# A change to a kernel

A Trainium2 kernel in raw Bass. Each change is traced through the code before it is run; then its result is given, and at the end why.

## The inputs

The reference program's inputs, by name, type and shape:

~~~text
L0_attn_x: float32 [2, 1024, 128]
L0_attn_Wq: float32 [128, 128]
L0_attn_bq: float32 [128]
L0_attn_Wk: float32 [128, 128]
L0_attn_bk: float32 [128]
L0_attn_Wv: float32 [128, 128]
L0_attn_bv: float32 [128]
L0_attn_Wa: float32 [16, 128]
L0_attn_ba: float32 [16]
L0_attn_Wb: float32 [16, 128]
L0_attn_bb: float32 [16]
L0_attn_conv_q: float32 [128, 1, 4]
L0_attn_conv_k: float32 [128, 1, 4]
L0_attn_conv_v: float32 [128, 1, 4]
L0_attn_Wo: float32 [128, 128]
L0_attn_bo: float32 [128]
L0_ffn_w_gate: float32 [352, 128]
L0_ffn_w_up: float32 [352, 128]
L0_ffn_w_down: float32 [128, 352]
L1_attn_Wqkv: float32 [128, 384]
L1_attn_bqkv: float32 [384]
L1_attn_Wproj: float32 [128, 128]
L1_attn_bproj: float32 [128]
L1_ffn_gate_w: float32 [128, 8]
L1_ffn_sh_gate: float32 [128, 256]
L1_ffn_sh_up: float32 [128, 256]
L1_ffn_sh_down: float32 [256, 128]
L1_ffn_rt_gate: float32 [8, 128, 256]
L1_ffn_rt_up: float32 [8, 128, 256]
L1_ffn_rt_down: float32 [8, 256, 128]
~~~

## The kernel

This version passes the check below. Parts that the changes do not touch are left out, as marked.

~~~python
import concourse.bass as bass
from concourse import mybir
from contextlib import ExitStack
F32 = mybir.dt.float32
BF16 = mybir.dt.bfloat16
I32 = mybir.dt.int32
ALU = mybir.AluOpType
ACT = mybir.ActivationFunctionType
AX = mybir.AxisListType
BATCH, SEQ, D = 2, 1024, 128
TOKENS = BATCH * SEQ
P = 128
TILES = TOKENS // P
# ... lines 14 to 30 left out
class Kernel:
    def __init__(self, nc, ctx):
        self.nc, self.ctx, self.stage = nc, ctx, 0
        self.x = self.sb("residual", [P, TILES, D])
        self.ident = self.sb("ident", [P, P])
# ... lines 36 to 40 left out
    def sb(self, name, shape, dt=F32, ctx=None):
        return (ctx or self.ctx).enter_context(self.nc.sbuf_tensor(name, shape, dt))
# ... lines 43 to 49 left out
    def in_stage(self, stage, *args):
        self.stage_sems = []
        stage(self, *args)
        self.nc.clear_and_free_semaphores(self.stage_sems)
        self.nc.all_engine_barrier()
        self.stage_sems = None
LN_STEPS = 7
class Norm:
    def __init__(self, k, tag, ctx, xn=None):
# ... lines 59 to 65 left out
        self.xn = xn if xn is not None else k.sb(f"xn{tag}", [P, TILES, D], ctx=ctx)
# ... lines 67 to 70 left out
    def on_vector_stats(self, ch):
# ... lines 72 to 81 left out
        nc.vector.tensor_scalar(self.var[:, :], tmp[:, 4, :], 1.0 / D, LN_EPS, ALU.mult, ALU.add).then_inc(self.s_var, 1)
# ... lines 83 to 88 left out
    def on_vector_apply(self, dve):
        dve.wait_ge(self.s_rstd, 1)
        for t in range(TILES):
            self.nc.vector.tensor_scalar(self.xn[:, t, :], self.k.x[:, t, :], self.mean[:, t:t + 1],
                                         self.rstd[:, t:t + 1], ALU.subtract, ALU.mult).then_inc(self.s_xn, 1)
class Quant:
# ... lines 95 to 99 left out
        self.xs = k.sb(f"q_xs{tag}", [P, width], ctx=ctx)
# ... lines 101 to 107 left out
    def on_vector(self, ch, src, slot, s_y):
        nc, xs, magic = self.nc, self.xs[:, :], self.magic[:, slot, :]
# ... lines 110 to 121 left out
def prepare(k, x_in, w_gate, w_up, w_down):
    nc = k.nc
    with ExitStack() as ctx:
# ... lines 125 to 132 left out
        with nc.Block() as block:
            @block.sync
            def _(sp):
                sp.dma_start(raw[:, 6 * D:], w_down).then_inc(s_w, 16)
                for m, w in enumerate((w_gate, w_up)):
                    sp.dma_start(raw[:, (3 * m) * D:(3 * m + 2) * D].rearrange("p (t c) -> p t c", t=2),
                                 w[0:2 * P, :].rearrange("(t p) c -> p t c", p=P)).then_inc(s_w, 16)
                    sp.dma_start(raw[0:FF - 2 * P, (3 * m + 2) * D:(3 * m + 3) * D], w[2 * P:FF, :]).then_inc(s_w, 16)
                sp.dma_start(k.x[:, :, :], x_in.rearrange("b (t p) c -> p (b t) c", p=P)).then_inc(s_x, 16)
                sp.wait_ge(s_x, 16)
            @block.gpsimd
            def _(pool):
                nc.gpsimd.memset(k.ident[:, :], 0.0).then_inc(k.s_ident, 1)
                pool.wait_ge(k.s_ident, 1)
                nc.gpsimd.affine_select(out=k.ident[:, :], in_=k.ident[:, :], compare_op=ALU.not_equal, fill=1.0,
                                        base=0, pattern=[[-1, P]], channel_multiplier=1).then_inc(k.s_ident, 1)
                pool.wait_ge(s_dve, Quant.STEPS + 1)
                q.on_gpsimd_round(0).then_inc(s_round, 1)
                pool.wait_ge(s_round, 1)
                q.on_gpsimd_scale(quantised[:, :], 0).then_inc(s_wq, 1)
            @block.vector
            def _(dve):
                ch = Chain(dve, s_dve)
                for m in range(2):
                    ins = nc.vector.memset(raw[FF - 2 * P:P, (3 * m + 2) * D:(3 * m + 3) * D], 0.0)
                ch.link(ins)
                dve.wait_ge(s_w, 5 * 16)
                q.on_vector(ch, raw[:, :], 0, s_y)
            @block.tensor
            def _(pe):
                pe.wait_ge(k.s_ident, 2)
                pe.wait_ge(s_wq, 1)
                for m in range(2):
                    for t, (o, n) in enumerate(KT):
                        nc.tensor.transpose(tp[:, m, o:o + n], quantised[0:n, (3 * m + t) * D:(3 * m + t + 1) * D],
                                            k.ident[0:n, 0:n])
                for t, (o, n) in enumerate(KT):
                    ins = nc.tensor.transpose(tp[0:n, 2, t * D:(t + 1) * D], quantised[:, 6 * D + o:6 * D + o + n],
                                              k.ident[:, :])
                ins.then_inc(s_tp, 1)
            @block.scalar
            def _(act):
                act.wait_ge(s_tp, 1)
                for m in range(2):
                    nc.scalar.copy(k.gu_wT[:, m * FF:(m + 1) * FF], tp[:, m, 0:FF])
                nc.scalar.copy(k.down_wT[:, 0:2, :].rearrange("p t c -> p (t c)"), tp[:, 2, 0:2 * D])
                nc.scalar.copy(k.down_wT[0:KT[2][1], 2, :], tp[0:KT[2][1], 2, 2 * D:3 * D])
def fp4_ffn(k, tag):
# ... lines 181 to 183 left out
    with ExitStack() as ctx:
# ... lines 185 to 194 left out
                def _(dve):
                    ch = Chain(dve, s_dve)
                    ln.on_vector_stats(ch)
                    ln.on_vector_apply(dve)
                    for h in range(2):
                        dve.wait_ge(ln.s_xn, (h + 1) * HALF)
                        q.on_vector(ch, ln.xn[:, h * HALF:(h + 1) * HALF, :].rearrange("p t c -> p (t c)"), h, None)
                    assert ch.n == LN_STEPS + 2 * Quant.STEPS
                @block.gpsimd
                def _(pool):
                    ln.on_gpsimd(pool)
                    for h in range(2):
                        pool.wait_ge(s_dve, LN_STEPS + (h + 1) * Quant.STEPS)
                        q.on_gpsimd_round(h).then_inc(s_round, 1)
                        pool.wait_ge(s_round, h + 1)
                        q.on_gpsimd_scale(xq[:, h * HALF:(h + 1) * HALF, :].rearrange("p t c -> p (t c)"), h).then_inc(s_xq, 1)
                @block.tensor
                def _(pe):
                    for h in range(2):
                        pe.wait_ge(s_xq, h + 1)
                        for t in range(h * HALF, (h + 1) * HALF):
                            ins = nc.tensor.transpose(tp[:, t // 4, (t % 4) * P:(t % 4 + 1) * P], xq[:, t, :], k.ident[:, :])
                            if t % 4 == 3:
                                ins.then_inc(s_tp, 1)
                @block.scalar
                def _(act):
                    for g in range(4):
                        act.wait_ge(s_tp, g + 1)
                        nc.scalar.copy(xqT[:, g * 4 * P:(g + 1) * 4 * P], tp[:, g, :])
        with ExitStack() as inner:
# ... lines 225 to 234 left out
            s_gu, s_silu, s_h, s_dve, s_round, s_hq, s_tp, s_hqT, s_yd, s_res = (k.sem(f"{n}{tag}") for n in names)
            PER = Quant.STEPS + 1
            with nc.Block() as block:
                @block.tensor
                def _(pe):
# ... lines 240 to 257 left out
                    for j in range(PAIRS):
# ... lines 259 to 264 left out
                        if j >= 1:
                            pe.wait_ge(s_res, j)
                        project()
                @block.scalar
                def _(act):
                    for j in range(PAIRS):
                        act.wait_ge(s_gu, j + 1)
                        if j >= 1:
                            act.wait_ge(s_h, j)
                        nc.scalar.activation(silu[:, :, :], gu[:, :, 0, 0:FF], ACT.Silu).then_inc(s_silu, 1)
                        act.wait_ge(s_tp, j + 1)
                        if j >= 1:
                            act.wait_ge(s_yd, j)
                        nc.scalar.copy(hqT[:, :, 0:2, :].rearrange("p s t c -> p s (t c)"), tp[:, :, 0:2 * P])
                        nc.scalar.copy(hqT[0:KT[2][1], :, 2, :], tp[0:KT[2][1], :, 2 * P:3 * P]).then_inc(s_hqT, 1)
                @block.vector
                def _(dve):
                    ch = Chain(dve, s_dve)
                    def residual(j):
                        dve.wait_ge(s_yd, j + 1)
                        xs = k.x[:, 2 * j:2 * j + 2, :].rearrange("p t c -> p (t c)")
                        nc.vector.scalar_tensor_tensor(xs, y[:, 0:2 * D], 0.5, xs, ALU.mult, ALU.add).then_inc(s_res, 1)
                    for j in range(PAIRS):
                        dve.wait_ge(s_silu, j + 1)
                        nc.vector.tensor_tensor(h[:, :, :], silu[:, :, :], gu[:, :, 1, 0:FF], ALU.mult).then_inc(s_h, 1)
# ... lines 290 to 297 left out
                def _(pool):
                    for j in range(PAIRS):
                        pool.wait_ge(s_dve, (j + 1) * Quant.STEPS)
                        q.on_gpsimd_round(j % 2).then_inc(s_round, 1)
                        pool.wait_ge(s_round, j + 1)
                        if j >= 1:
                            pool.wait_ge(s_tp, j)
                        q.on_gpsimd_scale(hq[:, :, :].rearrange("p s c -> p (s c)"), j % 2).then_inc(s_hq, 1)
# ... lines 306 to 310 left out
        def _(sp):
            sp.dma_start(out.rearrange("b (t p) c -> p (b t) c", p=P), k.x[:, :, :]).then_inc(s_out, 16)
            sp.wait_ge(s_out, 16)
HEADS = 16
DH = D // HEADS
# ... lines 316 to 319 left out
BANK = 512
NORM_EPS = 1e-6
def transposed_norm(k, tag, xnT, xn=None):
# ... lines 323 to 329 left out
            def _(dve):
                ln.on_vector_stats(Chain(dve, s_dve))
                ln.on_vector_apply(dve)
            @block.gpsimd
            def _(pool):
                ln.on_gpsimd(pool)
            @block.tensor
            def _(pe):
                for t in range(TILES):
                    pe.wait_ge(ln.s_xn, t + 1)
                    ins = nc.tensor.transpose(tp[:, t // 4, (t % 4) * P:(t % 4 + 1) * P], ln.xn[:, t, :], k.ident[:, :])
                    if t % 4 == 3:
                        ins.then_inc(s_tp, 1)
            @block.scalar
            def _(act):
                for g in range(4):
                    act.wait_ge(s_tp, g + 1)
                    nc.scalar.copy(xnT[:, g * 4 * P:(g + 1) * 4 * P], tp[:, g, :])
def delta_constants(k, ctx):
# ... lines 349 to 355 left out
    with nc.Block() as block:
        @block.gpsimd
        def _(pool):
            nc.gpsimd.memset(k.ones[:, :], 1.0).then_inc(s_m, 1)
            nc.gpsimd.memset(k.place[:, :, :], 0.0).then_inc(s_m, 1)
            pool.wait_ge(s_m, 2)
            m3 = lambda t: t[:, :].rearrange("p (h d) -> p h d", d=DH)
            nc.gpsimd.affine_select(out=m3(k.same_head), in_=m3(k.ones), compare_op=ALU.is_ge, fill=0.0, base=0,
                                    pattern=[[-DH, HEADS], [0, DH]], channel_multiplier=1).then_inc(s_m, 1)
            pool.wait_ge(s_m, 3)
            nc.gpsimd.affine_select(out=m3(k.same_head), in_=m3(k.same_head), compare_op=ALU.is_ge, fill=0.0,
                                    base=DH - 1, pattern=[[DH, HEADS], [0, DH]], channel_multiplier=-1).then_inc(s_m, 1)
        @block.vector
        def _(dve):
            dve.wait_ge(k.s_ident, 2)
            dve.wait_ge(s_m, 4)
            nc.vector.tensor_reduce(k.channel[:, :], k.ident[:, :].rearrange("p (h e) -> p e h", e=DH), AX.X,
                                    ALU.add).then_inc(s_v, 1)
            dve.wait_ge(s_v, 1)
            for e in range(DH):
                nc.vector.tensor_scalar(k.pick[:, e, :], k.same_head[:, :], k.channel[:, e:e + 1], None, ALU.mult)
                col = lambda t: t.rearrange("p (h d) -> p h d", d=DH)[:, :, e]
                nc.vector.tensor_copy(col(k.place[:, e, :]), col(k.same_head[:, :]))
# ... lines 379 to 421 left out
def delta_inputs(k, ctx, xnT, wT, gT, gwide, bias, taps, qT, kT, decay, nab, bv):
# ... lines 423 to 426 left out
    with ExitStack() as inner:
# ... lines 428 to 438 left out
        s_sel, s_inv, s_back = k.sem("s_sel"), k.sem("s_inv"), k.sem("s_back")
# ... lines 440 to 442 left out
        with nc.Block() as block:
            @block.gpsimd
            def _(pool):
                nc.gpsimd.memset(pad[:, :, :, 0:LEAD], 0.0)
                nc.gpsimd.memset(pad[:, :, :, LEAD + SEQ:PAD], 0.0).then_inc(s_pad, 1)
                nc.gpsimd.tensor_copy(from_row[:, :, :], k.ident[0:NN, 0:NN].unsqueeze(2).to_broadcast([NN, NN, P]))
                nc.gpsimd.memset(to_row[:, :, :], 0.0).then_inc(s_sel, 1)
                pool.wait_ge(s_sel, 1)
                nc.gpsimd.memset(to_row[:, :, :].rearrange("p a b -> p (a b)")[:, ::NN + 1], 1.0).then_inc(s_sel, 1)
                for m in range(2):
                    nc.gpsimd.tensor_copy(gwide[:, m, :].rearrange("p (h d) -> p h d", d=DH),
                                          gT[:, m, :].unsqueeze(2).to_broadcast([P, HEADS, DH])).then_inc(s_g, 1)
            @block.tensor
            def _(pe):
# ... lines 457 to 478 left out
                for n in range(NN):
                    if n >= 4:
                        pe.wait_ge(s_fin, n - 3)
                    nc.tensor.matmul(ps2[:, n % 4, :], from_row[:, n, :], norm[:, 1, :],
                                     start=True, stop=True).then_inc(s_back, 1)
# ... lines 484 to 507 left out
            def _(dve):
# ... lines 509 to 529 left out
                for n in range(NN):
                    m, c = n // NB, n % NB
                    dve.wait_ge(s_back, n + 1)
                    at = slice(c * BANK, (c + 1) * BANK)
                    nc.vector.tensor_tensor((qT, kT)[m][:, at], act_out[:, m, at], ps2[:, n % 4, :],
                                            ALU.mult).then_inc(s_fin, 1)
# ... lines 536 to 550 left out
            def _(pe):
                for n in range(NB * DH):
                    c, e = n // DH, n % DH
                    if n >= 8:
                        pe.wait_ge(s_ev[n % 2], (n - 8) // 2 + 1)
                    nc.tensor.matmul(ps[:, n % 8, :], k.pick[:, e, :], kT[:, c * BANK:(c + 1) * BANK],
                                     start=True, stop=True).then_inc(s_mm, 1)
            @block.scalar
            def _(act):
                for n in range(0, NB * DH, 2):
                    act.wait_ge(s_mm, n + 1)
                    nc.scalar.copy(target(n), source(n)).then_inc(s_ev[0], 1)
            @block.vector
            def _(dve):
                for n in range(1, NB * DH, 2):
                    dve.wait_ge(s_mm, n + 1)
                    nc.vector.tensor_copy(target(n), source(n)).then_inc(s_ev[1], 1)
def delta_scan(k, hist, decay, nab, bv, v3):
    nc = k.nc
    WIDE = NC * DH
    with ExitStack() as ctx:
# ... lines 572 to 581 left out
        spread = lambda ap: ap.unsqueeze(2).to_broadcast([P, NC, DH])
        def at(ap, t):
            return v3(ap)[:, :, t]
        def before(kind, t):
            return start[:, kind, :] if t == 0 else hist[:, kind, t - 1, :]
        with nc.Block() as block:
            @block.gpsimd
            def _(pool):
                nc.gpsimd.memset(start[:, 0, :], 0.0).then_inc(s_init, 1)
                nc.gpsimd.tensor_copy(by_chunk(start[:, 1, :]), k.channel[:, :].unsqueeze(1).to_broadcast([P, NC, DH])
                                      ).then_inc(s_init, 1)
                pool.wait_ge(s_init, 2)
                for t in range(CHUNK):
                    wait(pool, s_state1, t)
                    nc.gpsimd.tensor_tensor(by_chunk(decayed[:, 1, :]), by_chunk(before(1, t)), spread(at(decay[:, :], t)),
                                            ALU.mult).then_inc(s_dec1, 1)
                    wait(pool, s_state0, t)
                    nc.gpsimd.tensor_tensor(by_chunk(decayed[:, 0, :]), by_chunk(before(0, t)), spread(at(decay[:, :], t)),
                                            ALU.mult).then_inc(s_dec0, 1)
                    pool.wait_ge(s_wt1, t + 1)
                    nc.gpsimd.tensor_tensor(by_chunk(outer[:, 1, :]), spread(wt[:, 1, :]), by_chunk(hist[:, 0, t, :]),
                                            ALU.mult).then_inc(s_outer1, 1)
# ... lines 604 to 607 left out
            def _(dve):
                dve.wait_ge(s_init, 2)
                for t in range(CHUNK):
                    key = hist[:, 0, t, :]
                    wait(dve, s_state0, t)
                    nc.vector.tensor_tensor(prod[:, 0, :], before(0, t), key, ALU.mult).then_inc(s_prod, 1)
                    wait(dve, s_state1, t)
                    nc.vector.tensor_tensor(prod[:, 1, :], before(1, t), key, ALU.mult).then_inc(s_prod, 1)
# ... lines 616 to 618 left out
                    nc.vector.tensor_tensor(wt[:, 1, :], sk[:, 1, :], at(nab[:, :], t), ALU.mult).then_inc(s_wt1, 1)
                    nc.vector.tensor_reduce(sk[:, 0, :], by_chunk(prod[:, 0, :]), AX.X, ALU.add).then_inc(s_sk, 1)
                    dve.wait_ge(s_sk, 2 * t + 2)
                    nc.vector.tensor_tensor(wt[:, 0, :], sk[:, 0, :], at(nab[:, :], t), ALU.mult).then_inc(s_wt0, 1)
# ... lines 623 to 625 left out
                    nc.vector.tensor_tensor(by_chunk(outer[:, 0, :]), spread(wt[:, 0, :]), by_chunk(key),
                                            ALU.mult).then_inc(s_outer0, 1)
# ... lines 628 to 631 left out
def delta_starts(k, hist, qT, z):
    nc = k.nc
    LAST = CHUNK - 1
    with ExitStack() as ctx:
        fin = k.sb("fin", [P, 2, 4, BATCH, P], ctx=ctx)
        R = k.sb("R", [P, 2, BATCH, P], ctx=ctx)
        S = k.sb("S", [P, 2, BATCH, P], ctx=ctx)
        psR = k.ps("psR", [P, BATCH, BANK], ctx=ctx)
        psS = k.ps("psS", [P, 2, BANK // P, P], ctx=ctx)
        s_fin, s_chain, s_R, s_T, s_S, s_z, s_zero = (
            k.sem(n) for n in ("s_fin2", "s_chain", "s_R", "s_T", "s_S", "s_z", "s_Rzero"))
        s_fin = [s_fin, k.sem("s_fin3")]
        ends = hist[:, :, LAST, :].rearrange("p k (b n e) -> p k b n e", b=BATCH, e=DH)
        def spread(kind, c):
            return (fin[:, kind, c % 4].rearrange("p b (h e) -> p b h e", e=DH),
                    ends[:, kind, :, c, :].unsqueeze(2).to_broadcast([P, BATCH, HEADS, DH]))
        with nc.Block() as block:
            @block.gpsimd
            def _(pool):
                nc.gpsimd.memset(R[:, 0, :, :], 0.0).then_inc(s_R, BATCH)
                for c in range(CHUNKS - 1):
                    if c >= 4:
                        pool.wait_ge(s_chain, BATCH * (c - 3))
                    nc.gpsimd.tensor_copy(*spread(0, c)).then_inc(s_fin[0], 1)
            @block.tensor
            def _(pe):
                def wide(kind, c, b):
                    return fin[:, kind, c % 4, b, :]
                def z_of(c):
# ... lines 661 to 664 left out
                    ins.then_inc(s_z, 1)
                for c in range(CHUNKS):
# ... lines 667 to 669 left out
                    for b in range(BATCH):
                        pe.wait_ge(s_R, BATCH * c + b + 1)
                        if c < CHUNKS - 1:
                            nc.tensor.matmul(psR[:, b, 0:P], wide(0, c, b), k.ident[:, :], start=True, stop=False)
                            nc.tensor.matmul(psR[:, b, 0:P], wide(1, c, b), R[:, c % 2, b, :],
# ... lines 675 to 677 left out
                    for b in range(BATCH):
                        ins = nc.tensor.transpose(psS[:, c % 2, b, :], R[:, c % 2, b, :], k.ident[:, :])
# ... lines 680 to 684 left out
            def _(dve):
                def weigh_own(t):
                    st = hist[:, 0, t, :].rearrange("p (n e) -> p n e", e=DH)
                    qv = qT[:, :].rearrange("p (n t) -> p n t", t=CHUNK)[:, :, t].unsqueeze(2).to_broadcast([P, NC, DH])
                    nc.vector.tensor_tensor(st, st, qv, ALU.mult)
                for c in range(CHUNKS - 1):
                    for b in range(BATCH):
# ... lines 692 to 694 left out
                        nc.vector.tensor_tensor(R[:, (c + 1) % 2, b, :], psR[:, b, 0:P], k.same_head[:, :],
                                                ALU.mult).then_inc(s_R, 1)
# ... lines 697 to 700 left out
            def _(act):
# ... lines 702 to 707 left out
                for c in range(CHUNKS):
# ... lines 709 to 711 left out
                    if c >= 2:
                        act.wait_ge(s_z, c - 1)
                    nc.scalar.copy(S[:, c % 2], psS[:, c % 2, 0:BATCH]).then_inc(s_S, 1)
def delta_out(k, hist, z, v3, oT, woT, bo):
    nc = k.nc
    NB = TOKENS // BANK
    PERB = BANK // CHUNK
    PER_TILE = BANK // P
    with ExitStack() as ctx:
        ps = k.ps("out_ps", [P, NB, BANK], ctx=ctx)
        s_weighed, s_ready, s_o, s_copied, s_y = (k.sem(n) for n in ("s_weighed", "s_ready", "s_o", "s_ocopied", "s_y"))
        rows = hist[:, :, :, :].rearrange("p k t (n e) -> p k n t e", e=DH)
        with nc.Block() as block:
            @block.tensor
            def _(pe):
                def sums(kind, c, start, stop):
                    for e in range(DH):
                        ins = nc.tensor.matmul(ps[:, c, :], k.place[:, e, :], rows[:, kind, c * PERB:(c + 1) * PERB, :, e],
# ... lines 730 to 752 left out
            def _(dve):
                for c in range(NB):
                    at = slice(c * PERB, (c + 1) * PERB)
                    own, other = (hist[:, kind, :, :].rearrange("p t (n e) -> p t n e", e=DH)[:, :, at, :] for kind in range(2))
                    zv = v3(z[:, :])[:, at, :].rearrange("p n t -> p t n").unsqueeze(3).to_broadcast([P, CHUNK, PERB, DH])
                    nc.vector.tensor_tensor(other, other, zv, ALU.mult).then_inc(s_weighed, 1)
# ... lines 759 to 761 left out
                for c in range(NB):
                    dve.wait_ge(s_y, c + 1)
                    xs = k.x[:, PER_TILE * c:PER_TILE * (c + 1), :].rearrange("p t c -> p (t c)")
                    nc.vector.tensor_tensor(xs, xs, z[:, c * BANK:(c + 1) * BANK], ALU.add)
            @block.scalar
            def _(act):
                for c in range(NB):
                    act.wait_ge(s_o, c + 1)
                    nc.scalar.copy(oT[:, c * BANK:(c + 1) * BANK], ps[:, c, :]).then_inc(s_copied, 1)
EXPERTS = 8
# ... lines 772 to 777 stand in the diff
        self.shared_gu = k.sb("m_shared_gu", [P, 2, INNER], ctx=ctx)
        self.shared_down = k.sb("m_shared_down", [P, HALVES, D], ctx=ctx)
        self.gu = k.sb("m_gu", [P, EXPERTS, 2 * INNER], ctx=ctx)
        self.down = k.sb("m_down", [P, EXPERTS, HALVES * D], ctx=ctx)
        self.before = k.sb("m_before", [P, P], ctx=ctx)
        self.ones = k.sb("m_ones", [P, P], ctx=ctx)
# ... lines 784 to 789 stand in the diff
        nc = k.nc
        with nc.Block() as block:
            @block.sync
            def _(sp):
                sp.dma_start(self.router[:, :], w["gate_w"]).then_inc(self.s_w, 16)
                sp.dma_start(self.shared_gu[:, 0, :], w["sh_gate"]).then_inc(self.s_w, 16)
                sp.dma_start(self.shared_gu[:, 1, :], w["sh_up"]).then_inc(self.s_w, 16)
                sp.dma_start(self.shared_down[:, :, :], w["sh_down"].rearrange("(t p) c -> p t c", p=P)).then_inc(self.s_w, 16)
                for m, name in enumerate(("rt_gate", "rt_up")):
                    sp.dma_start(self.gu[:, :, m * INNER:(m + 1) * INNER], w[name].rearrange("e p i -> p e i")).then_inc(self.s_w, 16)
                sp.dma_start(self.down[:, :, :].rearrange("p e (t c) -> p e t c", c=D),
                             w["rt_down"].rearrange("e (t p) c -> p e t c", p=P)).then_inc(self.s_w, 16)
            @block.gpsimd
            def _(pool):
                nc.gpsimd.memset(self.ones[:, :], 1.0).then_inc(self.s_c, 1)
                pool.wait_ge(self.s_c, 1)
                nc.gpsimd.affine_select(out=self.before[:, :], in_=self.ones[:, :], compare_op=ALU.is_gt, fill=0.0,
                                        base=0, pattern=[[1, P]], channel_multiplier=-1)
# ... lines 808 to 813 stand in the diff
        where = k.sb(f"where{tag}", [P, TILES], I32, ctx=ctx)
        which = k.sb(f"which{tag}", [P, SLOTS], I32, ctx=ctx)
        s_scattered = k.sem(f"s_scattered{tag}")
# ... lines 817 to 827 stand in the diff
    with ExitStack() as ctx:
        f = lambda name, shape: k.sb(f"{name}{tag}", shape, ctx=ctx)
        logits = k.ps(f"logits{tag}", [P, BANK], ctx=ctx)
        counts = k.ps(f"counts{tag}", [P, 2, BANK], ctx=ctx)
        top, score, first = f("top", [P, TILES]), f("score", [P, TILES]), f("first", [P, TILES])
# ... lines 833 to 837 left out
        ended = f("ended", [P, SLOTS, EXPERTS])
        spot, owner, owner2 = f("spot", [P, TILES]), f("owner", [P, SLOTS]), f("owner2", [P, SLOTS])
        te = lambda ps: ps[:, 0:TILES * EXPERTS].rearrange("p (t e) -> p t e", e=EXPERTS)
        s_lg, s_top, s_sc, s_hot, s_cnt, s_dve = (k.sem(f"{n}{tag}") for n in ("s_lg", "s_top", "s_sc", "s_hot", "s_cnt", "s_rdve"))
        with nc.Block() as block:
            @block.tensor
            def _(pe):
                pe.wait_ge(moe.s_w, moe.LOADS * 16)
                for t in range(TILES):
                    ins = nc.tensor.matmul(logits[:, t * EXPERTS:(t + 1) * EXPERTS], xnT[:, t * P:(t + 1) * P],
                                           moe.router[:, :], start=True, stop=True)
                ins.then_inc(s_lg, 1)
                pe.wait_ge(s_hot, 1)
                hot = onehot[:, :, :].rearrange("p t e -> p (t e)")
                nc.tensor.matmul(counts[:, 0, 0:TILES * EXPERTS], moe.before[:, :], hot, start=True, stop=True)
                nc.tensor.matmul(counts[:, 1, 0:TILES * EXPERTS], moe.ones[:, :], hot, start=True, stop=True).then_inc(s_cnt, 1)
            @block.scalar
            def _(act):
                act.wait_ge(s_top, 1)
                nc.scalar.activation(score[:, :], top[:, :], ACT.Sigmoid).then_inc(s_sc, 1)
            @block.vector
            def _(dve):
                ch = Chain(dve, s_dve)
                wide = lambda t, shape: t.unsqueeze(2).to_broadcast(shape)
                dve.wait_ge(s_lg, 1)
                nc.vector.tensor_reduce(top[:, :], te(logits), AX.X, ALU.max).then_inc(s_top, 1)
                dve.wait_ge(s_top, 1)
                ch.link(nc.vector.tensor_tensor(eq[:, :, :], te(logits), wide(top[:, :], TE), ALU.is_equal))
                ch.link(nc.vector.tensor_tensor(ordered[:, :, :], eq[:, :, :], moe.falling[:, :].unsqueeze(1).to_broadcast(TE), ALU.mult))
# ... lines 867 to 873 stand in the diff
                for step in (1, 2, 4, 8):
                    src, dst = upto[a], upto[1 - a]
                    ch.mark(nc.vector.tensor_copy(dst[:, 0:step, :], src[:, 0:step, :]))
                    ch.link(nc.vector.tensor_tensor(dst[:, step:, :], src[:, step:, :], src[:, 0:TILES - step, :], ALU.add))
                    a = 1 - a
# ... lines 879 to 881 left out
                ch.link(nc.vector.tensor_tensor(more[:, :, :], wide(total[:, TILES - 1, :], [P, EXPERTS, TILES]),
                                                moe.full[:, :].unsqueeze(1).to_broadcast([P, EXPERTS, TILES]), ALU.is_gt))
                ch.link(nc.vector.tensor_reduce(tiles[0][:, :], more[:, :, :], AX.X, ALU.add))
                for n, step in enumerate((1, 2, 4)):
# ... lines 886 to 888 left out
                ch.mark(nc.vector.tensor_tensor(ended[:, :, :], tiles[3][:, :].unsqueeze(1).to_broadcast([P, SLOTS, EXPERTS]),
                                                wide(moe.slot[:, :], [P, SLOTS, EXPERTS]), ALU.is_le))
                ch.link(nc.vector.tensor_tensor(tiles[4][:, :], tiles[3][:, :], tiles[0][:, :], ALU.subtract))
                ch.mark(nc.vector.tensor_reduce(owner[:, :], ended[:, :, :], AX.X, ALU.add))
                for t in range(TILES):
                    ins = nc.vector.scalar_tensor_tensor(rank[:, t, :], tiles[4][:, :], float(P), rank2[:, t, :], ALU.mult, ALU.add)
                ch.link(ins)
                ch.mark(nc.vector.tensor_scalar(owner2[:, :], owner[:, :], EXPERTS - 1.0, None, ALU.min))
                ch.link(nc.vector.tensor_tensor(picked[:, :, :], rank[:, :, :], onehot[:, :, :], ALU.mult))
                ch.mark(nc.vector.tensor_copy(which[:, :], owner2[:, :]))
                ch.link(nc.vector.tensor_reduce(spot[:, :], picked[:, :, :], AX.X, ALU.add))
                nc.vector.tensor_copy(where[:, :], spot[:, :])
def moe_shared(k, moe, xnT, xs, where, rows_dram, s_scattered, tag):
    nc = k.nc
    NB = TOKENS // BANK
    with ExitStack() as ctx:
# ... lines 905 to 908 left out
        s_gu, s_silu, s_h, s_y, s_res = (k.sem(f"{n}{tag}") for n in ("s_sgu", "s_ssilu", "s_sh", "s_sy", "s_sres"))
        with nc.Block() as block:
            @block.gpsimd
            def _(pool):
                for t in range(TILES):
                    nc.gpsimd.indirect_dma_start(out=rows_dram[:, :],
                                                 out_offset=bass.IndirectOffsetOnAxis(ap=where[:, t:t + 1], axis=0),
                                                 in_=xs[:, t, :], in_offset=None).then_inc(s_scattered, 16)
                pool.wait_ge(s_scattered, 16 * TILES)
            @block.tensor
            def _(pe):
                def down(c):
                    for half in range(HALVES):
                        pe.wait_ge(s_h, HALVES * c + half + 1)
                    if c >= 2:
                        pe.wait_ge(s_res, c - 1)
                    for t in range(BANK // P):
                        for half in range(HALVES):
                            ins = nc.tensor.matmul(y[:, c % 2, t * D:(t + 1) * D], hT[:, half, t * P:(t + 1) * P],
                                                   moe.shared_down[:, half, :], start=(half == 0), stop=(half == HALVES - 1))
                    ins.then_inc(s_y, 1)
                for c in range(NB):
                    for half in range(HALVES):
                        if c >= 1:
                            pe.wait_ge(s_h, HALVES * (c - 1) + half + 1)
                        for m in range(2):
                            ins = nc.tensor.matmul(gu[:, half, m, :], moe.shared_gu[:, m, half * P:(half + 1) * P],
# ... lines 936 to 939 left out
            def _(act):
                for n in range(NB * HALVES):
                    act.wait_ge(s_gu, n + 1)
                    if n >= 2:
                        act.wait_ge(s_h, n - 1)
                    nc.scalar.activation(silu[:, n % 2, :], gu[:, n % 2, 0, :], ACT.Silu).then_inc(s_silu, 1)
            @block.vector
            def _(dve):
                def residual(c):
                    dve.wait_ge(s_y, c + 1)
                    xr = k.x[:, 4 * c:4 * c + 4, :].rearrange("p t c -> p (t c)")
                    nc.vector.scalar_tensor_tensor(xr, y[:, c % 2, :], 0.5, xr, ALU.mult, ALU.add).then_inc(s_res, 1)
                for n in range(NB * HALVES):
                    dve.wait_ge(s_silu, n + 1)
                    if n >= 2:
                        dve.wait_ge(s_y, n // 2)
                    nc.vector.tensor_tensor(hT[:, n % 2, :], silu[:, n % 2, :], gu[:, n % 2, 1, :], ALU.mult).then_inc(s_h, 1)
# ... lines 957 to 968 stand in the diff
        hT = k.sb(f"r_hT{tag}", [P, 2, INNER], ctx=ctx)
        results = k.sb(f"results{tag}", [P, SLOTS, D], ctx=ctx)
        back = k.sb(f"back{tag}", [P, TILES, D], ctx=ctx)
        tpx = k.ps(f"r_tpx{tag}", [P, 2, BANK], ctx=ctx)
        gu = k.ps(f"r_gu{tag}", [P, 2, BANK], ctx=ctx)
        tph = k.ps(f"r_tph{tag}", [P, 2, BANK], ctx=ctx)
        y = k.ps(f"r_y{tag}", [P, 2, BANK], ctx=ctx)
        names = ("s_rowsall", "s_tx", "s_xT", "s_rgu", "s_rsilu", "s_rh", "s_th", "s_hT", "s_ry", "s_rres", "s_stored", "s_backall")
        s_rows, s_tx, s_xT, s_gu, s_silu, s_h, s_th, s_hT, s_y, s_res, s_stored, s_back = (k.sem(f"{n}{tag}") for n in names)
        s_rows = [k.sem(f"s_rows{n}{tag}") for n in range(LOADS)]
        s_back = [k.sem(f"s_back{n}{tag}") for n in range(4)]
        tiled = lambda dram: dram.rearrange("(s p) c -> p s c", p=P)
        with nc.Block() as block:
            @block.sync
# ... lines 983 to 998 stand in the diff
                        pe.wait_ge(s_h, j - 1)
                    e = pe.value_load(which[0:1, j:j + 1], min_val=0, max_val=EXPERTS - 1)
                    nc.tensor.matmul(gu[:, j % 2, :], rowsT[:, j % 2, :], moe.gu[:, bass.ds(e, 1), :],
                                     start=True, stop=True).then_inc(s_gu, 1)
                    return e
                def turn_h(j):
# ... lines 1005 to 1007 left out
                    for t in range(HALVES):
                        ins = nc.tensor.transpose(tph[:, j % 2, t * P:(t + 1) * P], h[:, j % 2, t * P:(t + 1) * P], k.ident[:, :])
                    ins.then_inc(s_th, 1)
                def down(j, e):
                    pe.wait_ge(s_hT, j + 1)
                    if j >= 2:
                        pe.wait_ge(s_res, j - 1)
                    for t in range(HALVES):
                        ins = nc.tensor.matmul(y[:, j % 2, 0:D], hT[:, j % 2, t * P:(t + 1) * P],
                                               moe.down[:, bass.ds(e, 1), t * D:(t + 1) * D], start=(t == 0), stop=(t == HALVES - 1))
# ... lines 1018 to 1021 left out
                for j in range(SLOTS):
                    if j + 1 < SLOTS:
                        owner[j + 1] = gate_up(j + 1)
                    if j + 2 < SLOTS:
# ... lines 1026 to 1029 left out
                down(SLOTS - 1, owner.pop(SLOTS - 1))
            @block.scalar
            def _(act):
                def columns(j):
                    act.wait_ge(s_tx, j + 1)
                    if j >= 2:
                        act.wait_ge(s_gu, j - 1)
                    nc.scalar.copy(rowsT[:, j % 2, :], tpx[:, j % 2, 0:P]).then_inc(s_xT, 1)
# ... lines 1038 to 1044 left out
                for j in range(SLOTS):
# ... lines 1046 to 1049 left out
                    if j + 2 < SLOTS:
# ... lines 1051 to 1053 left out
            def _(dve):
                def result(j):
                    dve.wait_ge(s_y, j + 1)
                    nc.vector.tensor_copy(results[:, j, :], y[:, j % 2, 0:D]).then_inc(s_res, 1)
                for j in range(SLOTS):
                    dve.wait_ge(s_silu, j + 1)
                    if j >= 2:
                        dve.wait_ge(s_th, j - 1)
                    nc.vector.tensor_tensor(h[:, j % 2, :], silu[:, j % 2, :], gu[:, j % 2, INNER:2 * INNER], ALU.mult).then_inc(s_h, 1)
                    if j >= 2:
                        result(j - 2)
# ... lines 1065 to 1095 stand in the diff
PRODUCTS = 6
MAXROW = PRODUCTS * DH
HALFP = P // BATCH
SCALE = float(DH) ** -0.5
MASKED = -1e30
# ... lines 1101 to 1119 left out
MASKS = [[k for k, (j, par) in enumerate(item) if PLACE[j] % 2 == par] for item in ITEMS]
# ... lines 1121 to 1134 left out
def group_with(u):
    return u // NST * len(VALUES) + next(g for g, items in enumerate(VALUES) if u % NST in items)
# ... lines 1137 to 1148 left out
def ring_table():
    order, m = [], 0
# ... lines 1151 to 1156 left out
    place = {x: n for n, x in enumerate(order)}
    return {x: (n % SLOTS_ST, order[n - SLOTS_ST] if n >= SLOTS_ST else None) for x, n in place.items()}
def causal_attention(k, w, parts_dram, tag="_c"):
    nc = k.nc
    NB = TOKENS // BANK
    NQK = 2 * NB
    RING = 4
    ring = ring_table()
    with ExitStack() as ctx:
# ... lines 1166 to 1171 left out
        wide = k.sb("c_wide", [P, 2, D], ctx=ctx)
# ... lines 1173 to 1177 left out
        xnT = k.sb("xnT_c", [P, TOKENS], ctx=ctx)
# ... lines 1179 to 1214 left out
        with nc.Block() as block:
            @block.sync
            def _(sp):
# ... lines 1218 to 1220 left out
                sp.dma_start(wide[:, 0, :], w["bqkv"][2 * D:].rearrange("(a n) -> a n", a=1).to_broadcast([P, D])).then_inc(s_w, 16)
                sp.dma_start(wide[:, 1, :], w["bproj"].rearrange("(a n) -> a n", a=1).to_broadcast([P, D])).then_inc(s_w, 16)
                sp.dma_start(wp[:, :], w["wproj"]).then_inc(s_w, 16)
                for n in range(NQK):
                    c, m = n // 2, n % 2
                    sp.wait_ge(s_lo, n + 1)
                    for s0, part, count in COPIES[m]:
                        src = parts[:, n % RING, part:part + count, :] if count else parts[:, n % RING, part:part + 1, :].to_broadcast([P, 2, BANK])
                        sp.dma_start(parts_dram[m, :, :, s0:s0 + (count or 2), c * BANK:(c + 1) * BANK].rearrange("h d s t -> (h d) s t"),
                                     src).then_inc(s_out[n % RING], 16)
                    if n == 0:
                        sp.wait_ge(s_ones, 1)
                        for b in range(BATCH):
                            o = HALFP * b + MAXROW
                            sp.dma_start(KA[o:o + PARTS, :, :], ones[:, :].unsqueeze(1).to_broadcast([PARTS, HEADS, SEQ])).then_inc(s_fill, 16)
                for r in range(RING):
                    sp.wait_ge(s_out[r], 16 * len(COPIES[r % 2]) * NQK // RING)
                def gather(g):
                    h0, h1 = GROUPS[g]
                    for b in range(BATCH):
                        o, at = HALFP * b, slice(b * SEQ, (b + 1) * SEQ)
                        for m, dst in enumerate((QA, KA)):
# ... lines 1243 to 1260 left out
                rows = outs = 0
                for u in range(-1, HEADS * NST + 1):
                    while rows < rows_due(u):
                        send_rows(rows)
                        if EARLY + rows < len(GROUPS):
                            gather(EARLY + rows)
                        rows += 1
# ... lines 1268 to 1271 left out
            def _(pool):
# ... lines 1273 to 1283 left out
                nc.gpsimd.tensor_copy(sel[:, :, :, :], k.ident[:, :].rearrange("p (h s) -> p s h", s=DH).unsqueeze(3).to_broadcast(
                    [P, DH, HEADS, DH])).then_inc(s_set, 1)
                pool.wait_ge(s_set, 5)
                for n, base in enumerate((0, HALFP, -HALFP)):
                    nc.gpsimd.affine_select(out=shifted[:, n, :], in_=zb[:, :], compare_op=ALU.not_equal, fill=1.0, base=base,
                                            pattern=[[-1, P]], channel_multiplier=1).then_inc(s_set, 1)
                    nc.gpsimd.affine_select(out=shifted[:, 3 + n, :], in_=zb[:, :], compare_op=ALU.is_ge, fill=MASKED, base=base,
                                            pattern=[[-1, P]], channel_multiplier=1).then_inc(s_set, 1)
                pool.wait_ge(s_set, 11)
                for n, t in enumerate((idm, future)):
# ... lines 1294 to 1302 left out
                nc.gpsimd.tensor_tensor(k.x[:, :, :], k.x[:, :, :], wide[:, 1, :].unsqueeze(1).to_broadcast([P, TILES, D]),
# ... lines 1304 to 1320 left out
                def causal(u):
                    _, pieces = pieces_of(u)
                    starts = [pieces[m][3] + P * (PLACE[pieces[m][0]] // 2 - pieces[m][2]) for m in MASKS[u % NST]]
                    if starts:
                        pool.wait_ge(s_pt, u + 1)
                        for n, at in enumerate(starts):
                            diag = PT[:, u % PRING, :, at:at + P]
                            ins = nc.gpsimd.affine_select(out=diag, in_=diag, compare_op=ALU.is_ge, fill=0.0, base=0,
                                                          pattern=[[0, BATCH], [1, P]], channel_multiplier=-1)
                        ins.then_inc(s_mk, 1)
                rows = 0
                for u in range(-1, HEADS * NST):
                    while rows < (HEADS if u >= ENDED else maxima_due(u) // NMX):
                        split(rows)
                        rows += 1
# ... lines 1336 to 1338 left out
            def _(dve):
# ... lines 1340 to 1356 left out
                for g in range(4):
                    dve.wait_ge(s_v, g + 1)
                    b, j0 = g * 4 // QT, g * 4 % QT
                    nc.vector.tensor_tensor(V[:, b, j0:j0 + 4, :, 0:DH], bank[:, g, :].rearrange("p (j h d) -> p j h d", j=4, d=DH),
                                            wide[:, 0, :].rearrange("p (h d) -> p h d", d=DH).unsqueeze(1).to_broadcast([P, 4, HEADS, DH]),
# ... lines 1362 to 1378 left out
                for b in range(BATCH):
                    for par in range(2):
# ... lines 1381 to 1383 left out
                        nc.vector.tensor_tensor(y, y, bank[:, g, :].rearrange("p (n c) -> p n c", c=P), ALU.mult).then_inc(s_yn, 1)
# ... lines 1385 to 1390 left out
            def _(act):
# ... lines 1392 to 1418 left out
                rows = outs = 0
                for u in range(-1, HEADS * NST + 1):
# ... lines 1421 to 1425 left out
                    while rows < rows_due(u):
                        rows_out(rows)
                        rows += 1
# ... lines 1429 to 1432 left out
            def _(pe):
                def turn_tiles(c):
                    for t in range(4 * c, 4 * c + 4):
                        pe.wait_ge(ln.s_xn, t + 1)
                        o = PLACE[t % QT] % HALFQ * P
                        ins = nc.tensor.transpose(bank[:, c, o:o + P], ln.xn[:, t, :], k.ident[:, :])
# ... lines 1439 to 1461 left out
                def group_of(h):
                    return next(g for g, (h0, h1) in enumerate(GROUPS) if h0 <= h < h1)
                def max_item(m):
# ... lines 1465 to 1476 left out
                    for n, (i, spot) in enumerate(blocks):
# ... lines 1478 to 1503 left out
                def value_group(a):
# ... lines 1505 to 1510 left out
                    todo = [(k, u, x) for u in (h * NST + i for i in items) for k, x in enumerate(pieces_of(u)[1])]
# ... lines 1512 to 1517 left out
                maxima = rows = values = 0
                for u in range(-1, HEADS * NST):
# ... lines 1520 to 1524 left out
                    while rows < rows_due(u):
                        max_to_rows(rows)
                        rows += 1
# ... lines 1528 to 1542 left out
                    o = PLACE[t % QT] * P
                    ins = nc.tensor.matmul(bank[:, 4 + t // 4, (t % 4) * D:(t % 4 + 1) * D], YT[:, t // QT, o:o + P],
                                           wp[:, :], start=True, stop=True)
                    if t % 4 == 3:
                        ins.then_inc(s_y, 1)
# ... lines 1548 to 1568 stand in the diff
    import concourse.bacc as bacc
    from concourse.bass_utils import run_bass_kernel_spmd
    d0 = {n[len("L0_attn_"):]: np.asarray(v) for n, v in inputs.items() if n.startswith("L0_attn_")}
    arrays = {"x": d0["x"], "woT": d0["Wo"].T, "bo": d0["bo"].reshape(1, D)}
# ... lines 1573 to 1587 left out
    aps = {n: nc.dram_tensor(f"in_{n}", v.shape, mybir.dt.from_np(v.dtype), kind="ExternalInput").ap()
           for n, v in arrays.items()}
    out = nc.dram_tensor("out", (BATCH, SEQ, D), F32, kind="ExternalOutput").ap()
    build_program(nc, aps, out)
    r = run_bass_kernel_spmd(nc, [{f"in_{n}": v for n, v in arrays.items()}], core_ids=[0])
    return r.results[0]["out"]
~~~

## The check

Each version is built for the chip and then run in the instruction-level simulator with its race detector on. The run must end, and the outputs must be finite and agree with the reference within bounds. A version can fail by a data race, a semaphore race, a deadlock, NaN or inf, wrong values, a read of memory that it has not written, or a refusal by the build. The simulator fills memory that was never written with NaN and refuses most reads of bytes that still belong to an earlier tile.

## Change 1, to the kernel above

~~~diff
--- before.py
+++ after.py
@@ -772,6 +772,7 @@
 INNER = 256
 HALVES = INNER // P
 SLOTS = TILES + EXPERTS
+WIDE_ROW = D + 4
 class Moe:
     def __init__(self, k, ctx):
         self.router = k.sb("m_router", [P, EXPERTS], ctx=ctx)
@@ -784,6 +785,7 @@
         self.falling = k.sb("m_falling", [P, EXPERTS], ctx=ctx)
         self.full = k.sb("m_full", [P, TILES], ctx=ctx)
         self.slot = k.sb("m_slot", [P, SLOTS], ctx=ctx)
+        self.token = k.sb("m_token", [P, TILES], I32, ctx=ctx)
         self.s_w, self.s_c = k.sem("s_mw"), k.sem("s_mc")
         self.LOADS = 7
     def load(self, k, w):
@@ -808,6 +810,7 @@
                 for t, base, step in ((self.falling, EXPERTS, -1), (self.full, 0, P), (self.slot, 0, 1)):
                     nc.gpsimd.iota(t[:, :], pattern=[[step, t.shape[1]]], base=base, channel_multiplier=0,
                                    allow_small_or_imprecise_dtypes=True)
+                nc.gpsimd.iota(self.token[:, :], pattern=[[P, TILES]], base=0, channel_multiplier=1)
 def moe_ffn(k, moe, rows_dram, result_dram, tag):
     nc = k.nc
     with ExitStack() as ctx:
@@ -817,11 +820,11 @@
         with ExitStack() as inner:
             xn = k.sb(f"xn{tag}", [P, TILES, D], ctx=inner)
             xnT = k.sb(f"xnT{tag}", [P, TOKENS], ctx=inner)
-            xs = k.sb(f"xs{tag}", [P, TILES, D], ctx=inner)
+            xs = k.sb(f"xs{tag}", [P, TILES, WIDE_ROW], ctx=inner)
             transposed_norm(k, tag, xnT, xn)
             moe_route(k, moe, xn, xnT, xs, where, which, tag)
             moe_shared(k, moe, xnT, xs, where, rows_dram, s_scattered, tag)
-        moe_routed(k, moe, where, which, rows_dram, result_dram, tag)
+        moe_routed(k, moe, which, rows_dram, result_dram, tag)
 def moe_route(k, moe, xn, xnT, xs, where, which, tag):
     nc = k.nc
     TE = [P, TILES, EXPERTS]
@@ -867,7 +870,8 @@
                 ch.link(nc.vector.tensor_reduce(first[:, :], ordered[:, :, :], AX.X, ALU.max))
                 nc.vector.tensor_tensor(onehot[:, :, :], ordered[:, :, :], wide(first[:, :], TE), ALU.is_equal).then_inc(s_hot, 1)
                 dve.wait_ge(s_sc, 1)
-                nc.vector.tensor_tensor(xs[:, :, :], xn[:, :, :], wide(score[:, :], [P, TILES, D]), ALU.mult)
+                nc.vector.tensor_tensor(xs[:, :, 0:D], xn[:, :, :], wide(score[:, :], [P, TILES, D]), ALU.mult)
+                nc.vector.tensor_copy(xs[:, :, D:].bitcast(I32), moe.token[:, :].unsqueeze(2).to_broadcast([P, TILES, WIDE_ROW - D]))
                 dve.wait_ge(s_cnt, 1)
                 ch.link(nc.vector.tensor_copy(upto[0][:, :, :], te(counts[:, 1, :])))
                 a = 0
@@ -957,12 +961,12 @@
                     if n % 2 == 1 and n >= 3:
                         residual(n // 2 - 1)
                 residual(NB - 1)
-def moe_routed(k, moe, where, which, rows_dram, result_dram, tag):
+def moe_routed(k, moe, which, rows_dram, result_dram, tag):
     nc = k.nc
     LOADS = 6
     PART = SLOTS // LOADS
     with ExitStack() as ctx:
-        rows = k.sb(f"rows{tag}", [P, SLOTS, D], ctx=ctx)
+        rows = k.sb(f"rows{tag}", [P, SLOTS, WIDE_ROW], ctx=ctx)
         rowsT = k.sb(f"rowsT{tag}", [P, 2, P], ctx=ctx)
         silu = k.sb(f"r_silu{tag}", [P, 2, INNER], ctx=ctx)
         h = k.sb(f"r_h{tag}", [P, 2, INNER], ctx=ctx)
@@ -983,16 +987,17 @@
             def _(sp):
                 for n in range(LOADS):
                     sp.dma_start(rows[:, n * PART:(n + 1) * PART, :], tiled(rows_dram)[:, n * PART:(n + 1) * PART, :]).then_inc(s_rows[n], 16)
-                for n in range(LOADS):
-                    sp.wait_ge(s_res, (n + 1) * PART)
-                    sp.dma_start(tiled(result_dram)[:, n * PART:(n + 1) * PART, :], results[:, n * PART:(n + 1) * PART, :]).then_inc(s_stored, 16)
+                sp.wait_ge(s_stored, 16 * SLOTS)
+                for g in range(4):
+                    sp.dma_start(back[:, 4 * g:4 * g + 4, :], result_dram[4 * g * P:4 * (g + 1) * P, :].rearrange("(t p) c -> p t c", p=P)
+                                 ).then_inc(s_back[g], 16)
             @block.tensor
             def _(pe):
                 def to_columns(j):
                     pe.wait_ge(s_rows[j // PART], 16)
                     if j >= 2:
                         pe.wait_ge(s_xT, j - 1)
-                    nc.tensor.transpose(tpx[:, j % 2, 0:P], rows[:, j, :], k.ident[:, :]).then_inc(s_tx, 1)
+                    nc.tensor.transpose(tpx[:, j % 2, 0:P], rows[:, j, 0:D], k.ident[:, :]).then_inc(s_tx, 1)
                 def gate_up(j):
                     pe.wait_ge(s_xT, j + 1)
                     if j >= 2:
@@ -1065,31 +1070,39 @@
                 result(SLOTS - 2)
                 result(SLOTS - 1)
                 for g in range(4):
-                    dve.wait_ge(s_back[g], 16 * 4)
+                    dve.wait_ge(s_back[g], 16)
                     xr = k.x[:, 4 * g:4 * g + 4, :].rearrange("p t c -> p (t c)")
                     nc.vector.scalar_tensor_tensor(xr, back[:, 4 * g:4 * g + 4, :].rearrange("p t c -> p (t c)"), 0.5, xr,
                                                    ALU.mult, ALU.add)
             @block.gpsimd
             def _(pool):
-                pool.wait_ge(s_stored, 16 * LOADS)
-                for t in range(TILES):
-                    nc.gpsimd.indirect_dma_start(out=back[:, t, :], out_offset=None, in_=result_dram[:, :],
-                                                 in_offset=bass.IndirectOffsetOnAxis(ap=where[:, t:t + 1], axis=0)).then_inc(s_back[t // 4], 16)
-def clear_rows(k, rows_dram):
+                for n in range(LOADS):
+                    pool.wait_ge(s_rows[n], 16)
+                for j in range(SLOTS):
+                    pool.wait_ge(s_res, j + 1)
+                    nc.gpsimd.indirect_dma_start(out=result_dram[:, :],
+                                                 out_offset=bass.IndirectOffsetOnAxis(ap=rows[:, j, D:D + 1].bitcast(I32), axis=0),
+                                                 in_=results[:, j, :], in_offset=None).then_inc(s_stored, 16)
+def clear_rows(k, rows_drams):
     nc = k.nc
     s_z, s_c = k.sem("s_zeroed"), k.sem("s_cleared")
     with ExitStack() as ctx:
-        zero = k.sb("zero", [P, D], ctx=ctx)
+        blank = k.sb("blank", [P, SLOTS, WIDE_ROW], ctx=ctx)
         with nc.Block() as block:
+            @block.gpsimd
+            def _(pool):
+                nc.gpsimd.iota(blank[:, :, D:].bitcast(I32), pattern=[[P, SLOTS], [0, WIDE_ROW - D]], base=TOKENS, channel_multiplier=1
+                               ).then_inc(s_z, 1)
             @block.vector
             def _(dve):
-                nc.vector.memset(zero[:, :], 0.0).then_inc(s_z, 1)
+                nc.vector.memset(blank[:, :, 0:D], 0.0).then_inc(s_z, 1)
             @block.sync
             def _(sp):
-                sp.wait_ge(s_z, 1)
-                sp.dma_start(rows_dram.rearrange("(s p) c -> p s c", p=P),
-                             zero[:, :].unsqueeze(1).to_broadcast([P, SLOTS, D])).then_inc(s_c, 16)
-                sp.wait_ge(s_c, 16)
+                sp.wait_ge(s_z, 2)
+                for n, rows_dram in enumerate(rows_drams):
+                    sp.dma_start(rows_dram.rearrange("(s p) c -> p s c", p=P),
+                                 blank[:, :, :]).then_inc(s_c, 16)
+                sp.wait_ge(s_c, 32)
 QT = SEQ // P
 PARTS = 3
 COPIES = (((0, 0, 3), (3, 0, 2), (5, 0, 1)), ((3, 0, 3), (0, 1, 1), (1, 0, 0)))
@@ -1548,21 +1561,21 @@
 def build_program(nc, a, out):
     with ExitStack() as ctx:
         k = Kernel(nc, ctx)
-        rows_dram = nc.dram_tensor("sorted_rows", (SLOTS * P, D), F32, kind="Internal").ap()
-        result_dram = nc.dram_tensor("sorted_results", (SLOTS * P, D), F32, kind="Internal").ap()
+        rows_drams = [nc.dram_tensor(f"sorted_rows{n}", (SLOTS * P, WIDE_ROW), F32, kind="Internal").ap() for n in range(2)]
+        result_dram = nc.dram_tensor("routed_results", (TOKENS + SLOTS * P, D), F32, kind="Internal").ap()
         parts_dram = nc.dram_tensor("qk_parts_dram", (2, HEADS, DH, PRODUCTS, TOKENS), BF16, kind="Internal").ap()
         with ExitStack() as first:
             k.ffn_weights(first)
             prepare(k, a["x"], a["w_gate"], a["w_up"], a["w_down"])
-            clear_rows(k, rows_dram)
+            clear_rows(k, rows_drams)
             k.in_stage(fp4_ffn, "_f1")
             k.in_stage(delta_attention, a)
             k.in_stage(fp4_ffn, "_f2")
         moe = Moe(k, ctx)
         moe.load(k, a)
-        k.in_stage(moe_ffn, moe, rows_dram, result_dram, "_m1")
+        k.in_stage(moe_ffn, moe, rows_drams[0], result_dram, "_m1")
         k.in_stage(causal_attention, a, parts_dram)
-        k.in_stage(moe_ffn, moe, rows_dram, result_dram, "_m2")
+        k.in_stage(moe_ffn, moe, rows_drams[1], result_dram, "_m2")
         store(k, out)
 def kernel(**inputs):
     import numpy as np
~~~

### Trace

1. Hunks in order.
   - `WIDE_ROW = D + 4`: 132 floats, 528 bytes per row.
   - `moe.token`: I32 [128, 16], 64 bytes per partition.
   - `load`: one added Pool iota into `token`.
   - `moe_ffn`: `xs` becomes [P, 16, 132]; `where` is no longer passed to `moe_routed`.
   - `moe_route`: the product goes to `xs[:, :, 0:D]`; a DVE copy puts ids in columns 128 to 131.
   - `moe_routed`: `rows` becomes [P, 24, 132]. The SP stores are replaced by one wait and four loads of `back`. The transpose reads `rows[:, j, 0:D]`. DVE waits 16 on `s_back[g]`. Pool scatters 24 result tiles instead of gathering 16.
   - `clear_rows`: `blank` [P, 24, 132], written by Pool and DVE, stored to two DRAM buffers.
   - `build_program`: two `sorted_rows` buffers of 3072 x 132, and `routed_results` of 5120 x 128.

2. Is `token` the right number, and written before its read? `pattern=[[P, TILES]], base=0, channel_multiplier=1` gives 128*t + p: tile 0 partition 0 is 0, tile 7 partition 5 is 901, tile 15 partition 127 is 2047. Its Pool neighbours write `falling`, `full`, `slot` and `before`, none of them `token`. The reader is in `moe_route`, a later Block, with the whole of `transposed_norm` between. DVE's `ln.on_vector_apply` runs after Pool's `ln.on_gpsimd`, which stands behind `load` on Pool. The norm's exact Pool lines are left out, but the handover between Blocks is the one carrying `falling` to DVE as well. The id is in place.

3. Can the DVE copy damage the id? Source and destination are both I32: `xs[:, :, D:].bitcast(I32)` is [128, 16, 4], and the unsqueezed token broadcasts to [128, 16, 4]. The Trainium skill's VectorE page says integers are computed in fp32 and exact below 2^24; 2047 is far below. Element alignment: the column starts at byte 512 of a 528-byte row, a multiple of 4. Both operands are in SBUF.

4. Does the new copy upset its DVE neighbours? The line before writes columns 0:D, the copy writes D:, so the bytes are disjoint. The next instruction reads `counts` and writes `upto[0]`. The copy is not passed to `ch`, so the Chain's numbers keep their values. Its reader is the scatter in `moe_shared`, another Block, along with the first 128 columns.

5. Do the scatter's shapes agree? `in_=xs[:, t, :]` is 128 rows of 132 and `out=rows_dram[:, :]` has rows of 132. `where` is still passed to `moe_shared`. All 16 scatters are counted by `pool.wait_ge(s_scattered, 16 * TILES)`, i.e. 256, before that Block ends, so the loads in `moe_routed` follow landed data.

6. `clear_rows`: which bytes are written, and by whom? DVE fills columns 0:128 of 24 rows per partition. Pool fills 128:132 with `base=TOKENS`, pattern `[[P, SLOTS], [0, 4]]` and multiplier 1: 2048 + 128*s + p. Slot 0 partition 0 gives 2048, slot 23 partition 127 gives 2048 + 2944 + 127 = 5119. The two engines' writes interleave, but no byte is shared. Each raises `s_z` once, and SP waits for 2, the total, so one increment cannot stand for the other. The tail is fully written, so no NaN goes out.

7. Two DMAs share `s_c`. The Trainium skill's DMA page warns that two in flight on one semaphore make an intermediate value meaningless. The only wait is `sp.wait_ge(s_c, 32)`, the sum of 16 + 16, so it cannot pass early. `blank` is freed after that. The space, 24*132*4 = 12672 bytes in place of 512, is needed only here, after `prepare`'s own tensors are gone.

8. Do the row ids stay right through `moe_routed`? DRAM row r = 128*s + p is read into `rows[p, s, :]`. If a token was scattered there, the id is its token; else it is 2048 + r. For slot j the 128 ids are distinct, and over all 24 slots tokens go to 0..2047 once each and padding to 2048..5119 once each. The DMA page warns of repeated indices in one scatter; there are none. Capacity: eight experts need at most 16 + 7 = 23 tiles, under 24. The largest index, 5119, lies inside 5120 rows.

9. Would stale ids break the second layer? With one buffer, the first layer's ids would remain in what is padding the second time, and would collide. `rows_drams[0]` and `rows_drams[1]` are separate and each is cleared, so that question closes.

10. Pool's scatter loop. `for n in range(LOADS): pool.wait_ge(s_rows[n], 16)` covers six loads of 4 slots, hence every id read. For j = 0 `s_res` must reach 1, for j = 12 it is 13, for j = 23 it is 24. DVE's `result(j)` writes `results[:, j, :]` and increments in order, so each source is complete. `rows` is not written again, and `results` slots are distinct. The index operand is [128, 1] I32 in SBUF, as an offset column should be. Denormal-looking id bits travel by F32 to F32 DMA, with no cast or arithmetic.

11. Are the 24 scatters, which nothing orders among themselves, a race in DRAM? Their rows are disjoint by step 8. The 16 scatters in `moe_shared` have the same form with distinct rows. If a detector took the whole `result_dram[:, :]` as written by each, it would also object to those, which stand unchanged. This is a weak point but has nothing specific against it.

12. SP: `sp.wait_ge(s_stored, 16 * SLOTS)` is 384, and 24 increments of 16 make 384. All writes have landed when SP issues the loads. Group 0 reads DRAM rows 0:512, group 3 rows 1536:2048, as `(t p) c -> p t c`: row 128*t + p goes to `back[p, t]`, which matches step 2. All 2048 rows have been written by step 8; the padding rows are never read.

13. Counts on `s_back`: one DMA per group now, four gathers before, hence 16 in place of 64. DVE waits each before its residual. The removed SP stores were the waiters on `s_res`; Pool now waits it to 24. `s_stored` is waited to its full value, so nothing is pending at the stage's clear.

14. Is there a cycle? SP issues loads first. PE, ACT and DVE work down the slots without waiting on Pool or SP beyond `s_rows`. DVE finishes `result(SLOTS - 1)` before waiting on `s_back`; Pool needs only `s_res`; SP needs only Pool. The chain is DVE, Pool, SP, DVE, with no loop.

15. Second layer: `result_dram` is rewritten after the first layer's `back` loads were waited for by DVE and after `in_stage`'s `all_engine_barrier`. The PE transpose takes `rows[:, j, 0:D]`, 128 x 128, so the ids do not reach the matmul. Padding rows carry zeros and give finite results.

16. Weighing: no step leads to a failure. The riskiest access is the result scatter indexed by ids carried in `rows`. It closes on `pool.wait_ge(s_rows[n], 16)`, `pool.wait_ge(s_res, j + 1)` and the unique padding ids of `clear_rows`. What remains is small: unseen lines, and the treatment of indirect writes in step 11. The forecast is a pass.

Verdict before the run: it passes the check (chance of passing: 88 in 100).

### Result

The version passed the check. It also gave the right result on a Trainium2 chip.

## Why change 1 passed

A near version failed with a data race:

~~~text
RaceCondition: Single-core race (core 0)
WRITE(routed_results) without proper synchronization with prior op WRITE(routed_results) that updates s_stored_m1 to 48, but this WRITE only waited on s_stored_m1 >= 0 since its last clear or decrement (64 increments before that are not counted). Both are SDMA packets (numbered per (queue, engine) ring, over the whole run, in the order their producers registered them): prior is packet #18 on SWDGE queue 0 (qPoolDynamic) engine 9; current is packet #20 on SWDGE queue 0 (qPoolDynamic) engine 9: same ring (engine 9), but no packet from #18 up to (not including) #20 carries DMB or WB, and a bit on [cut]
[cut]
~~~

From that version to this one:

~~~diff
--- before.py
+++ after.py
@@ -1088,13 +1088,13 @@
     s_z, s_c = k.sem("s_zeroed"), k.sem("s_cleared")
     with ExitStack() as ctx:
-        blank = k.sb("blank", [P, WIDE_ROW], ctx=ctx)
+        blank = k.sb("blank", [P, SLOTS, WIDE_ROW], ctx=ctx)
         with nc.Block() as block:
             @block.gpsimd
             def _(pool):
-                nc.gpsimd.iota(blank[:, D:WIDE_ROW].bitcast(I32), pattern=[[0, WIDE_ROW - D]], base=TOKENS, channel_multiplier=1
+                nc.gpsimd.iota(blank[:, :, D:].bitcast(I32), pattern=[[P, SLOTS], [0, WIDE_ROW - D]], base=TOKENS, channel_multiplier=1
                                ).then_inc(s_z, 1)
             @block.vector
             def _(dve):
-                nc.vector.memset(blank[:, 0:D], 0.0).then_inc(s_z, 1)
+                nc.vector.memset(blank[:, :, 0:D], 0.0).then_inc(s_z, 1)
             @block.sync
             def _(sp):
@@ -1102,5 +1102,5 @@
                 for n, rows_dram in enumerate(rows_drams):
                     sp.dma_start(rows_dram.rearrange("(s p) c -> p s c", p=P),
-                                 blank[:, :].unsqueeze(1).to_broadcast([P, SLOTS, WIDE_ROW])).then_inc(s_c, 16)
+                                 blank[:, :, :]).then_inc(s_c, 16)
                 sp.wait_ge(s_c, 32)
 QT = SEQ // P
@@ -1563,5 +1563,5 @@
         k = Kernel(nc, ctx)
         rows_drams = [nc.dram_tensor(f"sorted_rows{n}", (SLOTS * P, WIDE_ROW), F32, kind="Internal").ap() for n in range(2)]
-        result_dram = nc.dram_tensor("routed_results", (TOKENS + P, D), F32, kind="Internal").ap()
+        result_dram = nc.dram_tensor("routed_results", (TOKENS + SLOTS * P, D), F32, kind="Internal").ap()
         parts_dram = nc.dram_tensor("qk_parts_dram", (2, HEADS, DH, PRODUCTS, TOKENS), BF16, kind="Internal").ap()
         with ExitStack() as first:
~~~

The place where it could most easily have broken is the result scatter. Pool issues 24 of them with no wait on `s_stored` between them, so each must write its own rows of `routed_results`. Two Pool DMAs that write the same row are not ordered by sharing a queue: the Trainium skill's DMA page gives the completion semaphore as the ordering a kernel author has, and the message reports two such writes on the same ring.

Rows that hold a token get that token's id, 0 to 2047, once each. Padding rows keep the id from `clear_rows`, where `pattern=[[P, SLOTS], [0, WIDE_ROW - D]], base=TOKENS, channel_multiplier=1` gives 2048 + 128*s + p. All of those differ, up to 5119, and `(TOKENS + SLOTS * P, D)` has 5120 rows.

In the near version the iota had no slot term and one `blank` row was broadcast over all slots. Padding at partition p had id 2048 + p in every slot, which is why `(TOKENS + P, D)` sufficed. Two tiles padded at the same partition then wrote the same row. The message names two writes of `routed_results`: the earlier takes `s_stored_m1` to 48, the third scatter, and the later waited only for 0. That the shared row was a padding row is likely: token ids are unique, and the differing lines change only padding ids and the room for them.

The trace in hindsight. The forecast was right. Step 8 decided it: token ids occur once each, padding ids are distinct and lie within 2048 to 5119, and the at most 23 tiles needed fit in 24 slots; these recount correctly. Its "padding to 2048..5119 once each" overstates: only 3072 - 2048 = 1024 rows are padding, so each of those ids occurs at most once, which is all the argument needs. Step 13 is false in "The removed SP stores were the waiters on `s_res`": PE's `down` waits on it too, with `pe.wait_ge(s_res, j - 1)`, and still does; the verdict is unaffected. Step 11's doubt is settled for the simulator: 24 unordered scatters to `result_dram[:, :]` passed, so the declared whole tensor did not make them conflict, and the near version's message is what colliding rows produce. Step 2's handover through `ln.on_gpsimd` and step 14's account of PE and ACT lean partly on left-out lines. Step 14 is also false in "Pool needs only `s_res`": Pool first waits on SP's loads with `pool.wait_ge(s_rows[n], 16)`, as step 10 says; SP issues those loads before its wait on `s_stored`, so there is still no cycle.

To carry over. When indirect DMA scatters are issued with no completion wait between them, check that their row indices are distinct across all of them, padding rows included, and that the destination has a row for each.
